# A change to a kernel

A Trainium2 kernel in raw Bass. Each change is traced through the code before it is run; then its result is given, and at the end why.

## The inputs

From the reference program:

~~~python
kernel_name = 'mk_xattn_ffn_d4_seqx_r4_e9e46a'
~~~

The reference program's inputs, by name, type and shape:

~~~text
x: float32 [16, 112, 256]
ctx_1024: float32 [16, 375, 256]
mask_BxS_ik0: int32 [16, 112]
mask_1xSxS2_ff0: float32 [1, 112, 375]
L0_xattn_wq: float32 [256, 256]
L0_xattn_wk: float32 [256, 256]
L0_xattn_wv: float32 [256, 256]
L0_xattn_wo: float32 [256, 256]
L0_xattn_bq: float32 [256]
L0_xattn_bk: float32 [256]
L0_xattn_bv: float32 [256]
L0_xattn_bo: float32 [256]
L0_ffn_Wg: float32 [256, 8]
L0_ffn_W1: float32 [8, 256, 1024]
L0_ffn_b1: float32 [8, 1024]
L0_ffn_W2: float32 [8, 1024, 256]
L0_ffn_b2: float32 [8, 256]
L1_xattn_kernel_q: float32 [1, 1, 256, 256]
L1_xattn_kernel_k: float32 [1, 1, 256, 256]
L1_xattn_kernel_v: float32 [1, 1, 256, 256]
L1_xattn_bias_q: float32 [256]
L1_xattn_bias_k: float32 [256]
L1_xattn_bias_v: float32 [256]
L1_ffn_ln1_g: float32 [256]
L1_ffn_ln1_b: float32 [256]
L1_ffn_Wqkv: float32 [256, 768]
L1_ffn_Wproj: float32 [256, 256]
L1_ffn_ln2_g: float32 [256]
L1_ffn_ln2_b: float32 [256]
L1_ffn_Wgate: float32 [256, 8]
L1_ffn_W1: float32 [8, 256, 1024]
L1_ffn_b1: float32 [8, 1024]
L1_ffn_W2: float32 [8, 1024, 256]
L1_ffn_b2: float32 [8, 256]
L2_xattn_Wq: float32 [256, 1024]
L2_xattn_Wk: float32 [256, 1024]
L2_xattn_Wv: float32 [256, 1024]
L2_xattn_Wo: float32 [1024, 256]
L2_ffn_w_gate: float32 [256, 8]
L2_ffn_b_gate: float32 [8]
L2_ffn_W1: float32 [8, 256, 1024]
L2_ffn_b1: float32 [8, 1024]
L2_ffn_W2: float32 [8, 1024, 256]
L2_ffn_b2: float32 [8, 256]
L3_xattn_W_Query: float32 [256, 1024]
L3_xattn_W_Key: float32 [256, 1024]
L3_xattn_W_Value: float32 [256, 1024]
L3_xattn_W_Output: float32 [1024, 256]
L3_xattn_B_Query: float32 [1024]
L3_xattn_B_Key: float32 [1024]
L3_xattn_B_Value: float32 [1024]
L3_xattn_B_Output: float32 [256]
L3_ffn_router_w: float32 [16, 256]
L3_ffn_router_bias: float32 [16]
L3_ffn_up_proj: float32 [16, 256, 128]
L3_ffn_gate_proj: float32 [16, 256, 128]
L3_ffn_down_proj: float32 [16, 128, 256]
L3_ffn_sh_gate: float32 [256, 256]
L3_ffn_sh_up: float32 [256, 256]
L3_ffn_sh_down: float32 [256, 256]
~~~

## The kernel

This version passes the check below. Parts that the changes do not touch are left out, as marked.

~~~python
from contextlib import ExitStack
import concourse.bass as bass
from concourse import mybir
F32 = mybir.dt.float32
I32 = mybir.dt.int32
U32 = mybir.dt.uint32
BF16 = mybir.dt.bfloat16
F32R = mybir.dt.float32r
ALU = mybir.AluOpType
ACT = mybir.ActivationFunctionType
AX = mybir.AxisListType.X
B, T, D = 16, 112, 256
S, SJ, J = 375, 125, 3
SP = 376
P = 128
DC = D // P
H = 16
HALF = 512
# ... lines 19 to 23 left out
        self.sem, self.start = sem, start
    def at(self, n):
        return n + self.start
    def stage_over(self, n):
        self.start += n
class Batch:
    def __init__(self, i, k):
        self.n = 2 * i + k
        self.half = i + k // 2
        self.par = k % 2
        self.i, self.k = i, k
    def __add__(self, d):
        return Batch(self.i, self.k + d)
def before(b, h, d):
    return (b, h - d) if h >= d else (b + -1, h - d + H)
class Core:
    def __init__(self, nc, ctx):
        self.nc, self.ctx, self.counters = nc, ctx, {}
        self.held, self.times_held = {}, 0
        self.bank = [ctx.enter_context(nc.psum_tensor(f"bank{i}", [P, HALF], F32)) for i in range(8)]
    def keep(self, name, shape, dt=F32):
        return self.ctx.enter_context(self.nc.sbuf_tensor(name, shape, dt))
    def counter(self, name):
        if name not in self.counters:
            start = 0 if name in BY_POOL_DMA else CREDIT
            self.counters[name] = Counter(self.ctx.enter_context(self.nc.semaphore(name)), start)
        return self.counters[name]
# ... lines 51 to 82 left out
def cross_attention(nc, core, name, ctx_in, w, dh, mask=None):
    E = H * dh
    EC = E // P
    NQ = -(-EC // 4)
# ... lines 87 to 89 left out
    NY = 2 if EC > 2 else 1
    YW = D // NY
    G = min(H, HALF // dh)
    NG = H // G
    scale = float(dh) ** -0.5
# ... lines 95 to 103 stand in the diff
    first_pieces = ["L0", "L1", "Q0", "Q1", "K0", "K1", "K2", "K3", "K4", "K5", "K6", "K7",
# ... lines 105 to 111 stand in the diff
    with ctx:
        def sb(n, shape, dt=F32):
            return ctx.enter_context(nc.sbuf_tensor(f"{name}_{n}", shape, dt))
        if wide:
            wq, wo, v = core.held["wq"], core.held["wo"], (core.held["v0"], core.held["v1"])
            wk, wv = v[0][:, 0:DC, :], v[1][:, 0:DC, :]
            wk_hi, wk_lo, wv_hi, wv_lo = (sb(n, [P, DC, E], F32R) for n in ("wk_hi", "wk_lo", "wv_hi", "wv_lo"))
# ... lines 119 to 133 stand in the diff
            v = [sb(f"v{i}", [P, J, E]) for i in range(2)]
            ctxT = [sb(f"ctxT{i}", [P, DC, S]) for i in range(2)]
            q = [sb(f"q{i}", [P, H, T]) for i in range(2)]
            kT = [sb(f"kT{i}", [P, EC, S]) for i in range(2)]
# ... lines 138 to 144 left out
        if wide:
            inverse = [sb(f"inverse{i}", [T, H]) for i in range(2)]
            weighed = core.counter("weighed")
# ... lines 148 to 151 left out
        if biased:
            bq, bk, bv = (sb(n, [P, EC]) for n in ("bq", "bk", "bv"))
            bo = sb("bo", [1, D])
        if mask:
# ... lines 156 to 162 left out
            barred_ready = core.counter("barred_ready")
        weights = core.counter("weights")
        ctx_here = [core.counter(f"ctx_here{i}") for i in range(2)]
        var_ready = core.counter("var_ready")
        rstd_ready = core.counter("rstd_ready")
# ... lines 168 to 172 left out
        probsT_ready = core.counter("probsT_ready")
        pv_done = core.counter("pv_done")
        o_ready = core.counter("o_ready")
        setup_done = core.counter("setup_done")
        cums = core.counter("cums")
# ... lines 178 to 184 stand in the diff
        def pieces_at(h, b_first, b_last):
            for p in order.get(h, []):
                if p[0] in "OY":
                    if not b_first:
                        yield p, -1
# ... lines 190 to 211 stand in the diff
            lasts = [p for p in every if p[0] in "OY"]
            before_ = [(lasts[-2], -1), (lasts[-1], -1)]
            out = {}
            for n, p in enumerate(tail):
                out[p] = (n % 2, before_[n % 2])
# ... lines 217 to 228 left out
        with nc.Block() as block:
            @block.sync
            def _(sp):
                if not wide:
                    for dst, src in ((wq, w["wq"]), (wk, w["wk"]), (wv, w["wv"]), (wo, w["wo"])):
                        sp.dma_start(dst[:, :, :], src).then_inc(weights.sem, 16)
                if biased:
                    for dst, src in ((bq, w["bq"]), (bk, w["bk"]), (bv, w["bv"]), (bo, w["bo"])):
                        sp.dma_start(dst[:, :], src).then_inc(weights.sem, 16)
# ... lines 238 to 245 left out
                if wide:
                    def load_wide(b):
                        sp.dma_start(ctxT[:, :, 0:S], ctx_in[bass.ds(b.n, 1)].rearrange("a p c s -> p (a c) s"))\
                            .then_inc(ctx_here[0].sem, 16)
# ... lines 250 to 277 stand in the diff
                with sp.Fori(0, (B - 2) // 2) as i:
                    for k in (2, 3):
# ... lines 280 to 284 left out
            def _(pe):
                def piece(p, b, slot):
# ... lines 287 to 290 left out
                    bank, m = ring[at], int(p[1])
# ... lines 292 to 294 left out
                    elif p[0] == "Q":
                        pe.wait_ge(taken["L"].sem, taken["L"].at(count("L1", b)))
# ... lines 297 to 302 left out
                    elif p[0] == "K" and wide:
                        pe.wait_ge(ctx_split.sem, ctx_split.at(b.n + 1))
# ... lines 305 to 308 left out
                    elif p[0] == "V" and wide:
                        pe.wait_ge(ctx_split.sem, ctx_split.at(b.n + 1))
# ... lines 311 to 327 left out
                    elif p[0] == "O":
                        pe.wait_ge(o_ready.sem, o_ready.at(NG * b.n + NG))
# ... lines 330 to 333 left out
                    else:
                        if wide:
                            pe.wait_ge(o_ready.sem, o_ready.at(NG * b.n + NG))
                        else:
                            pe.wait_ge(taken["O"].sem, taken["O"].at(count("O%d" % (NOT - 1), b)))
                        for c in range(EC):
                            ins = pe.matmul(bank[0:T, 0:YW], oT[:, c, :], wo[:, c, m * YW:(m + 1) * YW],
                                            start=(c == 0), stop=(c == EC - 1 and not biased))
                        if biased:
                            ins = pe.matmul(bank[0:T, 0:YW], core.ones[0:1, 0:T], bo[0:1, m * YW:(m + 1) * YW],
                                            start=False, stop=True)
# ... lines 345 to 359 stand in the diff
                        pe.wait_ge(taken["Q"].sem, taken["Q"].at(NQ * b.n + NQ))
                        pe.wait_ge(taken["K"].sem, taken["K"].at(EC * b.n + EC))
                        pe.wait_ge(barred_ready.sem, barred_ready.at(b.n + 1))
                    pe.matmul(psS[h % 2][0:T, 0:S], core.ident_b[0:T, 0:T], barred[b.par][:, :],
                              start=True, stop=False)
                    pe.matmul(psS[h % 2][0:T, 0:S], q[b.par][:, h, :], kT[b.par][:, h * dh // P, :],
                              start=False, stop=True).then_inc(scored.sem, 1)
# ... lines 367 to 377 stand in the diff
                    pe.wait_ge(probsT_ready.sem, probsT_ready.at(H * b.n + h + 2))
# ... lines 379 to 386 stand in the diff
                                            v[b.par][0:SJ, j, (h + i) * dh:(h + i + 1) * dh], probsT[(h + i) % NB][:, j, :],
                                            start=(j == 0), stop=(j == J - 1))
                    ins.then_inc(pv_done.sem, 1)
                def values(b, h):
                    pe.wait_ge(probsT_ready.sem, probsT_ready.at(H * b.n + h + 1))
                    if h == 0:
                        pe.wait_ge(taken["V"].sem, taken["V"].at(NV * b.n + NV))
                    if h % G == 0:
                        pe.wait_ge(o_ready.sem, o_ready.at(NG * b.n + h // G - 1))
                    bank = psO[(b.par * NG + h // G) % 2]
                    for j in range(J):
                        ins = pe.matmul(bank[0:T, h % G * dh:(h % G + 1) * dh], probsT[h % 2][:, j, :],
                                        v[b.par][0:SJ, j, h * dh:(h + 1) * dh], start=(j == 0), stop=(j == J - 1))
                    ins.then_inc(pv_done.sem, 1)
                def heads(b, b_first, b_last, split_next=True):
                    where = slots(b_first)
                    for h in range(H):
# ... lines 404 to 411 stand in the diff
                            at, (prior, pd) = where[p] if not b_last else last_where[p]
                            piece(p, b + d, (at, (prior, b + pd)))
                def first(b):
                    where = first_slots()
                    for p in first_pieces:
                        if wide and p in ("K0", "V0"):
                            pe.wait_ge(w_split.sem, w_split.at("KV".index(p[0]) + 1))
                        at, prior = where[p]
# ... lines 420 to 425 stand in the diff
                        pair_values(b, H - 2)
                    else:
                        turn(b, H - 1)
                        values(b, H - 2)
                        values(b, H - 1)
                    where = last_slots()
# ... lines 432 to 442 stand in the diff
                        .then_inc(cums.sem, 1)
                    pe.wait_ge(setup_done.sem, setup_done.at(2))
                run(heads, first, lambda *_: None, tail, pe)
            @block.scalar
            def _(act):
                act.preload_act_table(ACT.Exp)
                act.wait_ge(weights.sem, weights.at(16 * nweights))
                def take(p, b, at):
                    bank, m = ring[at], int(p[1])
                    if p[0] in "YQ":
                        return
                    act.wait_ge(made[p[0]].sem, made[p[0]].at(count(p, b)))
# ... lines 455 to 464 stand in the diff
                            ins = act.activation(kT[b.par][:, m, :], bank[:, 0:S], ACT.Identity, bias=bk[:, m:m + 1])
                        else:
                            ins = act.activation(kT[b.par][:, m, :], bank[:, 0:S], ACT.Copy)
# ... lines 468 to 470 left out
                    else:
# ... lines 472 to 476 left out
                        else:
                            ins = act.activation(oT[:, cs[0]:cs[-1] + 1, :],
                                                 bank[:, 0:len(cs) * T].rearrange("p (c t) -> p c t", t=T), ACT.Copy)
                    ins.then_inc(taken[p[0]].sem, 1)
# ... lines 481 to 487 stand in the diff
                    tails = [p for p in every if p[0] in "OY"]
                    for h in range(H):
                        if wide and not (b_first and h < lag):
                            take_probsT(*before(b, h, lag))
# ... lines 492 to 495 left out
                        for p, d in pieces_at(h, b_first, b_last):
                            take(p, b + d, where[p][0] if not b_last else tails.index(p) % 2)
                def first(b):
                    where = first_slots()
                    for p in first_pieces:
# ... lines 501 to 508 stand in the diff
                run(heads, first, None, tail, act)
            @block.gpsimd
            def _(pool):
# ... lines 512 to 515 left out
                def weigh(b, h):
                    pool.wait_ge(exped.sem, exped.at(H * b.n + h + 1))
                    pool.tensor_tensor(inverse[b.par][:, h:h + 1], sums[b.par][:, h:h + 1], core.neg_one[0:T, :], ALU.pow)
                    pool.drain()
                    pool.tensor_scalar(probs[h % NB][:, :], probs[h % NB][:, :], inverse[b.par][:, h:h + 1], None, ALU.mult)\
                        .then_inc(weighed.sem, 1)
# ... lines 522 to 530 stand in the diff
                with pool.Fori(0, B - 1) as i:
                    pool.wait_ge(var_ready.sem, var_ready.at(i + 2))
# ... lines 533 to 535 left out
            def _(dve):
                def x_of(b):
                    return core.x[:, bass.ds(b.n, 1), :].rearrange("t a d -> t (a d)")
                def normalise_start(b):
# ... lines 540 to 543 left out
                    dve.tensor_scalar(stats[:, 8:9], stats[:, 7:8], 1e-5, None, ALU.add).then_inc(var_ready.sem, 1)
# ... lines 545 to 548 left out
                def bar(b):
                    dve.tensor_scalar(barred[b.par][:, :], keys[:, :], last_key[:, bass.ds(b.n, 1)], NEG,
                                      ALU.is_gt, ALU.mult).then_inc(barred_ready.sem, 1)
                def take(p, b, at):
                    bank, m = ring[at], int(p[1])
# ... lines 554 to 567 stand in the diff
                        xb = core.x[:, bass.ds(b.n, 1), m * YW:(m + 1) * YW].rearrange("t a d -> t (a d)")
                        ins = dve.tensor_tensor(xb, bank[0:T, 0:YW], xb, ALU.add)
                    elif EC > 2:
                        cs = range(4 * m, min(4 * m + 4, EC))
                        src = bank[:, 0:len(cs) * T].rearrange("p (c t) -> p c t", t=T)
# ... lines 573 to 589 left out
                def split_ctx(b):
# ... lines 591 to 593 left out
                    dve.tensor_tensor(ctx_lo[b.par][:, :, :], ctxT[:, :, :], ctx_hi[b.par][:, :, :].bitcast(F32),
                                      ALU.subtract).then_inc(ctx_split.sem, 1)
                def high_queries(b, m):
                    dve.drain()
                    for i in range(2):
                        rows = slice(i * dh, (i + 1) * dh)
                        dve.tensor_copy(q_hh[b.par][rows, 8 * m + i:8 * m + 8:2, :], q[rows, :, :])
                def low_queries(b, m):
                    dve.drain()
                    for i in range(2):
                        rows = slice(i * dh, (i + 1) * dh)
                        ins = dve.tensor_tensor(q_ll[b.par][rows, 8 * m + i:8 * m + 8:2, :], q[rows, :, :],
                                                q_hh[b.par][rows, 8 * m + i:8 * m + 8:2, :].bitcast(F32), ALU.subtract)
                    ins.then_inc(q_split.sem, 1)
                def head_max(b, h):
                    dve.wait_ge(scored.sem, scored.at(H * b.n + h + 1))
                    dve.tensor_reduce(negmax[b.par][:, h:h + 1], psS[h % 2][0:T, 0:S], AX, ALU.max,
                                      negate=True).then_inc(maxed.sem, 1)
# ... lines 612 to 622 stand in the diff
                                          ALU.add).then_inc(o_ready.sem, 1)
                    else:
                        dve.tensor_copy(oT[:, cs, :], src).then_inc(o_ready.sem, 1)
                def divide(b, g):
# ... lines 627 to 629 left out
                    dve.wait_ge(pv_done.sem, pv_done.at(H * b.n + (g + 1) * G))
                    dve.reciprocal(inverse[:, g * G:(g + 1) * G], sums[b.par][:, g * G:(g + 1) * G])
                    dve.drain()
                    bank = psO[(b.par * NG + g) % 2]
                    dve.tensor_tensor(o[:, g * G * dh:(g + 1) * G * dh].rearrange("t (h e) -> t h e", e=dh),
                                      bank[0:T, 0:G * dh].rearrange("t (h e) -> t h e", e=dh),
                                      inverse[:, g * G:(g + 1) * G].unsqueeze(2).broadcast_to([T, G, dh]),
                                      ALU.mult).then_inc(o_ready.sem, 1)
                def heads(b, b_first, b_last, split_next=True):
                    where = slots(b_first)
                    tails = [p for p in every if p[0] in "OY"]
                    for h in range(H):
# ... lines 642 to 659 stand in the diff
                        if wide and not b_last:
                            if h == 8 and split_next:
# ... lines 662 to 687 left out
                if wide:
                    for whole, low, high in ((wk, wk_lo, wk_hi), (wv, wv_lo, wv_hi)):
                        dve.tensor_copy(high[:, :, :], whole)
                        dve.drain()
                        dve.tensor_tensor(low[:, :, :], whole, high[:, :, :].bitcast(F32), ALU.subtract)\
                            .then_inc(w_split.sem, 1)
# ... lines 694 to 697 left out
                if mask:
                    dve.tensor_copy(stepsf[:, :], steps[:, :]).then_inc(setup_done.sem, 1)
                    dve.wait_ge(cums.sem, cums.at(1))
                    dve.tensor_copy(last_key[:, :], psS[0][0:T, 0:B]).then_inc(setup_done.sem, 1)
                dve.drain()
                run(heads, first, None, tail, dve)
        weights.stage_over(16 * nweights)
        if wide:
# ... lines 706 to 715 stand in the diff
        for s in (var_ready, rstd_ready, normed_ready):
            s.stage_over(B)
        for s in (scored, maxed, exped, turned, probsT_ready):
# ... lines 719 to 730 left out
def normalise_start(dve, stats, src, var_ready):
# ... lines 732 to 735 left out
    dve.tensor_scalar(stats[:, 8:9], stats[:, 7:8], 1e-5, None, ALU.add).then_inc(var_ready.sem, 1)
# ... lines 737 to 742 left out
def route(nc, core, name, w, E, topk, how, tile):
    affine = "g" in w
    src = core.held["y"] if affine else core.x
    biased = "bg" in w
# ... lines 747 to 751 left out
    with ctx:
        def sb(n, shape, dt=F32):
            return ctx.enter_context(nc.sbuf_tensor(f"{name}_route_{n}", shape, dt))
# ... lines 755 to 763 left out
        logits, logits2, eq1, eq2, both, scratch = (sb(n, [T, B, E]) for n in
                                                    ("logits", "logits2", "eq1", "eq2", "both", "scratch"))
# ... lines 766 to 783 left out
        var_ready = core.counter("var_ready")
        rstd_ready = core.counter("rstd_ready")
# ... lines 786 to 808 left out
        GROUPS, GB = 2, B // 2
        with nc.Block() as block:
            @block.sync
            def _(sp):
                for dst, s in loads:
                    sp.dma_start(dst[tuple([slice(None)] * len(dst.shape))], s).then_inc(weights.sem, 16)
# ... lines 815 to 835 left out
            def _(pe):
                pe.wait_ge(weights.sem, weights.at(16 * len(loads)))
                def turn(b):
                    pe.wait_ge(normed_ready.sem, normed_ready.at(b + 1))
                    if b >= 4:
                        pe.wait_ge(taken_L.sem, taken_L.at(b - 3))
                    for k in range(DC):
                        ins = pe.transpose(psL[b % 4][:, k * T:(k + 1) * T], h_all[:, b, k * P:(k + 1) * P],
                                           core.ident[0:T, 0:T])
                    ins.then_inc(made_L.sem, 1)
# ... lines 846 to 864 left out
            def _(act):
# ... lines 866 to 868 left out
                for b in range(B):
# ... lines 870 to 872 left out
                    if affine:
                        for k in range(DC):
                            ins = act.activation(turned(b)[:, k, :], psL[b % 4][:, k * T:(k + 1) * T], ACT.Identity,
                                                 bias=shift[:, k:k + 1], scale=gain[:, k:k + 1])
# ... lines 877 to 883 left out
            def _(dve):
# ... lines 885 to 896 left out
                for g in range(GROUPS):
                    v.wait_ge(rstd_ready.sem, rstd_ready.at(g + 1))
                    for b in range(g * GB, (g + 1) * GB):
                        v.tensor_scalar(h_all[:, b, :], src[:, b, :], moments[:, b, 0:1], rstd[:, b:b + 1],
                                        ALU.subtract, ALU.mult).then_inc(normed_ready.sem, 1)
# ... lines 902 to 924 left out
                v.tensor_tensor(scratch[:, :, :], logits[:, :, :], over_e(m1), ALU.subtract).then_inc(to_exp.sem, 1)
                if topk == 2:
# ... lines 927 to 930 left out
                    v.tensor_tensor(both[:, :, :], eq1[:, :, :], eq2[:, :, :], ALU.add).then_inc(to_count.sem, 1)
# ... lines 932 to 1026 left out
def expert_tiles(nc, core, name, w, tile, NT, func, dynamic):
# ... lines 1028 to 1032 left out
    with ctx:
        def sb(n, shape, dt=F32):
            return ctx.enter_context(nc.sbuf_tensor(f"{name}_{n}", shape, dt))
# ... lines 1036 to 1055 left out
        def rows(dram, t):
            return dram[bass.ds(t.n * tile, tile), :].rearrange("(c p) d -> p c d", p=CW)
        with nc.Block() as block:
            @block.sync
            def _(sp):
                def store(t):
                    sp.dma_start(rows(slots_out, t), ys[t.par][:, :, :]).then_inc(stored[t.par].sem, 16)
# ... lines 1063 to 1106 left out
            def _(pe):
                def turn(t):
                    pe.wait_ge(x_here[t.par].sem, x_here[t.par].at(16 * t.half + 16))
                    pe.wait_ge(xT_taken.sem, xT_taken.at(t.n))
                    for k in range(DC):
                        for c in range(CH):
                            ins = pe.transpose(psX[k][:, c * CW:(c + 1) * CW], xs[t.par][:, c, k * P:(k + 1) * P],
                                               core.ident[0:CW, 0:CW])
                    ins.then_inc(xT_made.sem, 1)
# ... lines 1116 to 1137 left out
            def _(act):
                act.preload_act_table(func)
                def take_xT(t):
                    act.wait_ge(xT_made.sem, xT_made.at(t.n + 1))
                    for k in range(DC):
                        if affine:
                            ins = act.activation(xT[:, k, :], psX[k][:, 0:tile], ACT.Identity,
                                                 bias=shift[:, k:k + 1], scale=gain[:, k:k + 1])
# ... lines 1146 to 1182 left out
def combine(nc, core, name, topk, next_loads=()):
# ... lines 1184 to 1217 left out
def dense_experts(nc, core, name, w, NE):
    GT, GB = 4 * T, 4
    NG = B // GB
    ctx = ExitStack()
    with ctx:
        def sb(n, shape, dt=F32):
            return ctx.enter_context(nc.sbuf_tensor(f"{name}_{n}", shape, dt))
# ... lines 1225 to 1235 left out
        with nc.Block() as block:
# ... lines 1237 to 1291 left out
            def _(dve):
# ... lines 1293 to 1297 left out
                def add(e, g):
# ... lines 1299 to 1320 left out
def relu_attention(nc, core, name, ctx_in, w):
    scale = float(D) ** -0.5
    ctx = ExitStack()
    with ctx:
        def sb(n, shape, dt=F32):
            return ctx.enter_context(nc.sbuf_tensor(f"{name}_{n}", shape, dt))
        wq, wk, wv = (sb(n, [P, DC, D]) for n in ("wq", "wk", "wv"))
        bq, bk, bv = sb("bq", [P, DC]), sb("bk", [P, DC]), sb("bv", [1, D])
# ... lines 1329 to 1339 left out
        var_ready = core.counter("var_ready")
        rstd_ready = core.counter("rstd_ready")
# ... lines 1342 to 1345 left out
        taken = {c: core.counter(f"taken_{c}") for c in "LQKVY"}
        loads = [(wq, w["wq"]), (wk, w["wk"]), (wv, w["wv"]), (bq, w["bq"]), (bk, w["bk"]), (bv, w["bv"]),
                 (maskT, w["maskT"])]
        psL, psQ, psK, psV, psS, psY = (core.bank[0], core.bank[1], core.bank[2:4], core.bank[4:6], core.bank[6],
# ... lines 1350 to 1357 left out
        with nc.Block() as block:
# ... lines 1359 to 1383 left out
                    pe.wait_ge(taken["K"].sem, taken["K"].at(DC * b.n))
# ... lines 1385 to 1388 left out
                        ins.then_inc(made["K"].sem, 1)
# ... lines 1390 to 1417 left out
                    pe.wait_ge(taken["K"].sem, taken["K"].at(DC * b.n + DC))
# ... lines 1419 to 1444 left out
                        act.wait_ge(made["K"].sem, made["K"].at(DC * b.n + (c + 1)))
                        act.activation(kT[b.par][:, c, :], psK[c][:, 0:S], ACT.Relu, bias=bk[:, c:c + 1])\
                            .then_inc(taken["K"].sem, 1)
# ... lines 1448 to 1473 left out
            def _(dve):
# ... lines 1475 to 1482 left out
                def heads(b, last):
# ... lines 1484 to 1488 left out
                    src = psS[0:SJ, 0:J * T].rearrange("p (j t) -> p j t", t=T)
# ... lines 1490 to 1506 left out
def self_attention(nc, core, name, w):
    HG, G = 4, 4
    ctx = ExitStack()
    with ctx:
        def sb(n, shape, dt=F32):
            return ctx.enter_context(nc.sbuf_tensor(f"{name}_{n}", shape, dt))
# ... lines 1513 to 1532 left out
        var_ready = core.counter("var_ready")
        rstd_ready = core.counter("rstd_ready")
# ... lines 1535 to 1537 left out
        probsT_ready, pv_done = core.counter("probsT_ready"), core.counter("pv_done")
        o_ready = core.counter("o_ready")
        qk_made, rope_done = core.counter("qkv_made"), core.counter("rope_done")
# ... lines 1541 to 1543 left out
        taken = {c: core.counter(f"taken_{c}") for c in "LVOY"}
# ... lines 1545 to 1547 left out
        psS, psT, psO = core.bank[4:6], core.bank[6], core.bank[7]
# ... lines 1549 to 1556 left out
        with nc.Block() as block:
            @block.sync
            def _(sp):
                for dst, s in loads:
                    sp.dma_start(dst[tuple([slice(None)] * len(dst.shape))], s).then_inc(weights.sem, 16)
# ... lines 1562 to 1568 left out
            def _(pe):
# ... lines 1570 to 1578 left out
                def project_qk(b):
                    pe.wait_ge(taken["L"].sem, taken["L"].at(b.n + 1))
                    pe.wait_ge(rope_done.sem, rope_done.at(b.n))
# ... lines 1582 to 1591 left out
                def turn_rotated(b, before_):
                    pe.wait_ge(rope_done.sem, rope_done.at(b.n + 1))
# ... lines 1594 to 1609 left out
                def turn(b, g):
                    pe.wait_ge(exped.sem, exped.at(HG * b.n + (g + 1)))
                    for h in range(G):
                        ins = pe.transpose(psT[0:T, h * T:(h + 1) * T], probs[g % 2][:, h, :], core.ident[0:T, 0:T])
                    ins.then_inc(turned.sem, 1)
                def values(b, g):
                    pe.wait_ge(probsT_ready.sem, probsT_ready.at(HG * b.n + (g + 1)))
                    if g == 0:
                        pe.wait_ge(taken["V"].sem, taken["V"].at(b.n + 1))
                        pe.wait_ge(o_ready.sem, o_ready.at(b.n))
# ... lines 1620 to 1624 left out
                def turn_outputs(b, after):
                    pe.wait_ge(o_ready.sem, o_ready.at(b.n + 1))
# ... lines 1627 to 1680 left out
            def _(act):
                act.preload_act_table(ACT.Exp)
                act.wait_ge(weights.sem, weights.at(16 * len(loads)))
                def take_tokens(b):
                    act.wait_ge(made["L"].sem, made["L"].at(b.n + 1))
                    for k in range(DC):
                        ins = act.activation(hT[:, k, :], psL[:, k * T:(k + 1) * T], ACT.Identity,
                                             bias=shift[:, k:k + 1], scale=gain[:, k:k + 1])
                    ins.then_inc(taken["L"].sem, 1)
                def take_values(b):
                    act.wait_ge(made["V"].sem, made["V"].at(b.n + 1))
                    act.activation(v[b.par][:, :], psV[0:T, 0:D], ACT.Copy).then_inc(taken["V"].sem, 1)
# ... lines 1693 to 1700 left out
                def exps(b, g):
                    act.wait_ge(maxed.sem, maxed.at(HG * b.n + (g + 1)))
                    for h in range(G):
                        at = G * g + h
                        ins = act.activation(probs[g % 2][:, h, :], psS[g % 2][0:T, h * T:(h + 1) * T], ACT.Exp,
                                             bias=negmax[b.par][:, at:at + 1], accum_out=sums[b.par][:, at:at + 1])
                    ins.then_inc(exped.sem, 1)
                def take_probsT(b, g):
                    act.wait_ge(turned.sem, turned.at(HG * b.n + (g + 1)))
                    act.activation(probsT[g % 2][:, :, :], psT[0:T, 0:G * T].rearrange("p (h t) -> p h t", t=T),
                                   ACT.Copy).then_inc(probsT_ready.sem, 1)
# ... lines 1712 to 1742 left out
            def _(dve):
# ... lines 1744 to 1757 left out
                def rotate(b):
# ... lines 1759 to 1766 left out
                    dve.tensor_tensor(turned_q[:, :, :], turned_q[:, :, :], turned_by[:, :, :], ALU.add)\
                        .then_inc(rope_done.sem, 1)
# ... lines 1769 to 1781 left out
                def divide(b):
# ... lines 1783 to 1785 left out
                    dve.tensor_tensor(o[:, :].rearrange("t (h e) -> t h e", e=16),
                                      psO[0:T, 0:D].rearrange("t (h e) -> t h e", e=16),
                                      inverse[:, :].unsqueeze(2).broadcast_to([T, H, 16]), ALU.mult)\
                        .then_inc(o_ready.sem, 1)
                def add(b):
                    dve.wait_ge(made["Y"].sem, made["Y"].at(b.n + 1))
                    y, x = batch_row(core.held["y"], b), batch_row(core.x, b)
                    dve.tensor_tensor(y, psR[0:T, 0:D], y, ALU.add).then_inc(taken["Y"].sem, 1)
# ... lines 1794 to 1845 left out
        core = Core(nc, ctx)
        core.start_sem = ctx.enter_context(nc.semaphore("start_sem"))
        core.x = core.keep("x", [T, B, D])
        core.ident = core.keep("ident", [P, P])
        core.ident_b = core.keep("ident_b", [P, P], BF16)
        core.neg_half = core.keep("neg_half", [P, 1])
        core.neg_one = core.keep("neg_one", [P, 1])
        core.ones = core.keep("ones", [P, P])
        core.gate = core.keep("gate", [T, 2, B])
        core.slot_in, core.slot_out = core.keep("slot_in", [T, 2, B], U32), core.keep("slot_out", [T, 2, B], U32)
        core.eid = core.keep("eid", [1, 40], I32)
        core.filled_sem = ctx.enter_context(nc.semaphore("filled_sem"))
        core.zeroed_sem = ctx.enter_context(nc.semaphore("zeroed_sem"))
        core.slots_in = nc.dram_tensor("slots_in", [4 * B * T, D], F32, kind="Internal").ap()
        core.slots_out = nc.dram_tensor("slots_out", [TILES["L0"] * TILE, D], F32, kind="Internal").ap()
        core.consts, core.tiles = a, TILES
# ... lines 1862 to 1872 left out
TILES = {"L0": (2 * B * T - 8) // TILE + 8, "L1": 8, "L2": (B * T - 8) // TILE + 8}
BY_POOL_DMA = ["scattered"] + [f"gathered{r}" for r in range(8)]
SIGNALS = (["start_loaded", "stored", "weights", "ctx_here0", "ctx_here1", "var_ready", "rstd_ready", "normed_ready",
# ... lines 1876 to 1882 stand in the diff
    l3 = {n: a["L3_" + n] for n in ("wq", "wk", "wv", "wo", "bq", "bk", "bv", "bo")}
    m = {n: a[n] for n in ("steps", "upto", "keys", "headmask")}
# ... lines 1885 to 1892 left out
    def held(tensors, *steps):
        with ExitStack() as ctx:
            for n, shape in tensors.items():
                core.times_held += 1
                core.held[n] = ctx.enter_context(nc.sbuf_tensor(f"{n}_{core.times_held}", shape, F32))
# ... lines 1898 to 1902 left out
    def combine_and_attend(name, topk, next_name, w):
# ... lines 1904 to 1909 left out
        E = 64 * H
# ... lines 1911 to 1914 left out
    route_L1, tiles_L1 = sparse("L1", f1, 2, "cap", CAPACITY, ACT.Gelu, False)
# ... lines 1916 to 1923 left out
                        tiles_L1, lambda: combine_and_attend("L1", 2, "L2", l2)),
# ... lines 1925 to 1930 left out
def lay_out(inputs):
    import numpy as np
    def rows(w):
# ... lines 1934 to 2006 left out
~~~

## The check

Each version is built for the chip and then run in the instruction-level simulator with its race detector on. The run must end, and the outputs must be finite and agree with the reference within bounds. A version can fail by a data race, a semaphore race, a deadlock, NaN or inf, wrong values, a read of memory that it has not written, or a refusal by the build. The simulator fills memory that was never written with NaN and refuses most reads of bytes that still belong to an earlier tile.

## Change 1, to the kernel above

~~~diff
--- before.py
+++ after.py
@@ -95,9 +95,9 @@
     biased = "bk" in w
     wide = EC > 2
     if wide:
-        order = {0: ["V0"], 1: ["K0"], 2: ["V1"], 3: ["K1"], 4: ["V2"], 5: ["K2", "Y0"], 6: ["L0", "L1"],
-                 7: ["Y1"], 8: ["K3"], 9: ["K4", "K5"], 10: ["Q0"], 11: ["V3"], 12: ["Q1"],
-                 13: ["K6", "K7"], 14: ["V4"], 15: ["V5"]}
+        order = {0: ["K0", "K1"], 1: ["K2"], 2: ["L0", "L1", "K3"], 3: ["V0"], 4: ["V1"], 5: ["K4"], 6: ["Y0"],
+                 7: ["V2"], 8: ["Y1"], 9: ["K5"], 10: ["Q0"], 11: ["V3"], 12: ["Q1"], 13: ["V4"],
+                 14: ["K6"], 15: ["V5", "K7"]}
     else:
         order = {0: ["K0"], 2: ["K1"], 5: ["O0"], 7: ["Y0", "L0", "L1"], 9: ["Q0"], 10: ["V0"],
                  12: ["V1"], 14: ["V2"]}
@@ -105,7 +105,7 @@
                     "V0", "V1", "V2", "V3", "V4", "V5"]
     every = [p for ps in order.values() for p in ps]
     first_pieces = [p for p in first_pieces if p in every]
-    lag = 2 if wide else 1
+    lag = 3 if wide else 1
     NB = 4 if wide else 2
     per_batch = {"L": 2, "Q": NQ, "K": EC, "V": NV, "O": 0 if wide else NOT, "Y": NY}
     ctx = ExitStack()
@@ -119,15 +119,15 @@
             ctxT = sb("ctxT", [P, DC, SP])
             ctx_hi = [sb(f"ctx_hi{i}", [P, DC, SP], F32R) for i in range(2)]
             ctx_lo = [sb(f"ctx_lo{i}", [P, DC, SP], F32R) for i in range(2)]
-            keys_hl = [sb(f"keys_hl{i}", [P, H, SP], F32R) for i in range(2)]
+            keys_hi, keys_lo = ([sb(f"{n}{i}", [P, EC, SP], F32R) for i in range(2)] for n in ("keys_hi", "keys_lo"))
             q_hh = [sb(f"q_hh{i}", [P, H, T], F32R) for i in range(2)]
             q_ll = [sb(f"q_ll{i}", [P, H, T], F32R) for i in range(2)]
+            q_zeroed = core.counter("q_zeroed")
             q = sb("q", [P, 4, T])
             w_split = core.counter("w_split")
             ctx_split = core.counter("ctx_split")
             k_high = core.counter("k_high")
             q_split = core.counter("q_split")
-            q_copied = [core.counter(f"q_copied{m}") for m in range(NQ)]
         else:
             wq, wk, wv = (sb(n, [P, DC, E]) for n in ("wq", "wk", "wv"))
             wo = sb("wo", [P, EC, D])
@@ -178,7 +178,12 @@
         made = {c: core.counter(f"made_{c}") for c in "LQKVOY"}
         taken = {c: core.counter(f"taken_{c}") for c in "LQKVOY"}
         nweights = 4 + (4 if biased else 0) + (4 if mask else 0)
-        psS, psT, psO, ring = core.bank[0:2], core.bank[2:4], core.bank[4:6], core.bank[6:8]
+        if wide:
+            psS, psT, psO, ring = core.bank[0:2], core.bank[2:3], core.bank[3:4], core.bank[4:8]
+        else:
+            psS, psT, psO, ring = core.bank[0:2], core.bank[2:4], core.bank[4:6], core.bank[6:8]
+        def own_bank(p):
+            return wide and p[0] == "K"
         def count(piece, b):
             n = per_batch[piece[0]]
             return b.n * n + (int(piece[1]) + 1)
@@ -190,22 +195,31 @@
                 elif not b_last:
                     yield p, 1
         def slots(b_first):
-            last_two = first_pieces[-2:] if b_first else every[-2:]
+            last_two = [p for p in (first_pieces if b_first else every) if not own_bank(p)][-2:]
             before_ = [(last_two[0], 0), (last_two[1], 0)]
             out, n = {}, 0
             for h in range(H):
                 for p, d in pieces_at(h, b_first, False):
+                    m = int(p[1])
+                    if own_bank(p):
+                        out[p] = (2 + m % 2, ("K%d" % ((m - 2) % EC), d if m >= 2 else d - 1))
+                        continue
                     out[p] = (n % 2, before_[n % 2])
                     before_[n % 2] = (p, d)
                     n += 1
             assert n % 2 == 0
             return out
         def first_slots():
-            out, before_ = {}, [None, None]
-            for n, p in enumerate(first_pieces):
+            out, before_, n = {}, [None, None], 0
+            for p in first_pieces:
+                m = int(p[1])
+                if own_bank(p):
+                    out[p] = (2 + m % 2, ("K%d" % (m - 2), 0) if m >= 2 else None)
+                    continue
                 out[p] = (n % 2, before_[n % 2])
                 before_[n % 2] = (p, 0)
-            assert len(first_pieces) % 2 == 0
+                n += 1
+            assert n % 2 == 0
             return out
         def last_slots():
             tail = [p for p in every if p[0] in "OY"]
@@ -250,28 +264,11 @@
                     def next_ctx(b):
                         sp.wait_ge(ctx_split.sem, ctx_split.at(b.n))
                         load_wide(b)
-                    def copy_queries(b):
-                        for m in range(NQ):
-                            sp.wait_ge(q_split.sem, q_split.at(NQ * b.n + (m + 1)))
-                            for part in (q_hh, q_ll):
-                                for i in range(2):
-                                    rows, other = slice(i * dh, (i + 1) * dh), slice((1 - i) * dh, (2 - i) * dh)
-                                    heads_ = slice(8 * m + i, 8 * m + 8, 2)
-                                    sp.dma_start(part[b.par][other, heads_, :].bitcast(F32),
-                                                 part[b.par][rows, heads_, :].bitcast(F32)).then_inc(q_copied[m].sem, 16)
                     load_wide(Batch(0, 0))
                     next_ctx(Batch(0, 1))
-                    next_ctx(Batch(0, 2))
-                    copy_queries(Batch(0, 0))
-                    next_ctx(Batch(0, 3))
-                    copy_queries(Batch(0, 1))
-                    with sp.Fori(0, (B - 4) // 2) as i:
-                        next_ctx(Batch(i, 4))
-                        copy_queries(Batch(i, 2))
-                        next_ctx(Batch(i, 5))
-                        copy_queries(Batch(i, 3))
-                    copy_queries(Batch(0, B - 2))
-                    copy_queries(Batch(0, B - 1))
+                    with sp.Fori(0, (B - 2) // 2) as i:
+                        next_ctx(Batch(i, 2))
+                        next_ctx(Batch(i, 3))
                     return
                 load(Batch(0, 0))
                 load(Batch(0, 1))
@@ -345,15 +342,17 @@
                     ins.then_inc(made[p[0]].sem, 1)
                 def scores(b, h):
                     if wide:
-                        at, c = h * dh % P, h * dh // P
-                        if c % 4 == 0 and at == 0:
-                            pe.wait_ge(q_copied[c // 4].sem, q_copied[c // 4].at(64 * b.n + 64))
-                        if at == 0:
+                        c = h // 2
+                        if h % 8 == 0:
+                            pe.wait_ge(q_split.sem, q_split.at(NQ * b.n + h // 8 + 1))
+                        if h % 2 == 0:
                             pe.wait_ge(taken["K"].sem, taken["K"].at(EC * b.n + (c + 1)))
                         pe.wait_ge(exped.sem, exped.at(H * b.n + h - 1))
-                        pe.matmul(psS[h % 2][0:T, 0:SP], q_hh[b.par][:, h, :], keys_hl[b.par][:, h, :],
+                        pe.matmul(psS[h % 2][0:T, 0:SP], q_hh[b.par][:, h, :], keys_hi[b.par][:, c, :],
                                   start=True, stop=False)
-                        pe.matmul(psS[h % 2][0:T, 0:SP], q_ll[b.par][:, h, :], keys_hl[b.par][:, h, :],
+                        pe.matmul(psS[h % 2][0:T, 0:SP], q_hh[b.par][:, h, :], keys_lo[b.par][:, c, :],
+                                  start=False, stop=False)
+                        pe.matmul(psS[h % 2][0:T, 0:SP], q_ll[b.par][:, h, :], keys_hi[b.par][:, c, :],
                                   start=False, stop=True).then_inc(scored.sem, 1)
                         return
                     if h == 0:
@@ -367,11 +366,11 @@
                 def turn(b, h):
                     if wide:
                         pe.wait_ge(weighed.sem, weighed.at(H * b.n + h + 1))
-                        pe.wait_ge(probsT_ready.sem, probsT_ready.at(H * b.n + h - 1))
+                        pe.wait_ge(probsT_ready.sem, probsT_ready.at(H * b.n + h))
                     else:
                         pe.wait_ge(exped.sem, exped.at(H * b.n + h + 1))
                     for j in range(J):
-                        ins = pe.transpose(psT[h % 2][0:SJ, j * T:(j + 1) * T],
+                        ins = pe.transpose(psT[h % len(psT)][0:SJ, j * T:(j + 1) * T],
                                            probs[h % NB][:, j * SJ:(j + 1) * SJ], core.ident[0:T, 0:T])
                     ins.then_inc(turned.sem, 1)
                 def pair_values(b, h):
@@ -379,8 +378,8 @@
                     if h == 0:
                         pe.wait_ge(taken["V"].sem, taken["V"].at(NV * b.n + NV))
                     if h % G == 0:
-                        pe.wait_ge(o_ready.sem, o_ready.at(NG * b.n + h // G - 1))
-                    bank, at = psO[(b.par * NG + h // G) % 2], h % G // 2 * T
+                        pe.wait_ge(o_ready.sem, o_ready.at(NG * b.n + h // G))
+                    bank, at = psO[0], h % G // 2 * T
                     for j in range(J):
                         for i in range(2):
                             ins = pe.matmul(bank[i * dh:(i + 1) * dh, at:at + T],
@@ -404,8 +403,8 @@
                         scores(b, h)
                         if not (b_first and h < lag):
                             turn(*before(b, h, lag))
-                        if wide and h % 2 == 0 and not (b_first and h < 4):
-                            pair_values(*before(b, h, 4))
+                        if wide and h % 2 == 1 and not (b_first and h < 5):
+                            pair_values(*before(b, h, 5))
                         if not wide and not (b_first and h < 2):
                             values(*before(b, h, 2))
                         for p, d in pieces_at(h, b_first, b_last):
@@ -420,6 +419,7 @@
                         piece(p, b, (at, prior and (prior[0], b)))
                 def tail(b):
                     if wide:
+                        turn(b, H - 3)
                         turn(b, H - 2)
                         pair_values(b, H - 4)
                         turn(b, H - 1)
@@ -432,11 +432,14 @@
                     for p in [p for p in every if p[0] in "OY"]:
                         at, (prior, d) = where[p]
                         piece(p, b, (at, (prior, b + d)))
-                last_where, prior_ = {}, [(every[-2], 0), (every[-1], 0)]
+                closing = [p for p in every if not own_bank(p)][-2:]
+                last_where, prior_ = {}, [(closing[0], 0), (closing[1], 0)]
                 for n, p in enumerate([p for p in every if p[0] in "OY"]):
                     last_where[p] = (n % 2, prior_[n % 2])
                     prior_[n % 2] = (p, -1)
                 pe.wait_ge(weights.sem, weights.at(16 * nweights))
+                if wide:
+                    pe.wait_ge(q_zeroed.sem, q_zeroed.at(1))
                 if mask:
                     pe.wait_ge(setup_done.sem, setup_done.at(1))
                     pe.matmul(psS[0][0:T, 0:B], upto[:, :], stepsf[:, :], start=True, stop=True)\
@@ -455,10 +458,8 @@
                     if p[0] == "L":
                         ins = act.activation(hT[:, m, :], bank[:, 0:T], ACT.Copy)
                     elif p[0] == "K" and wide:
-                        for i in range(2):
-                            rows = slice(i * dh, (i + 1) * dh)
-                            act.activation(keys_hl[b.par][rows, 2 * m + i, :], bank[rows, 0:SP], ACT.Identity,
-                                           bias=bk[rows, m:m + 1] if biased else 0.0).then_inc(k_high.sem, 1)
+                        act.activation(keys_hi[b.par][:, m, :], bank[:, 0:SP], ACT.Identity,
+                                       bias=bk[:, m:m + 1] if biased else 0.0).then_inc(k_high.sem, 1)
                         return
                     elif p[0] == "K":
                         if biased:
@@ -481,7 +482,7 @@
                 def take_probsT(b, h):
                     act.wait_ge(turned.sem, turned.at(H * b.n + h + 1))
                     act.activation(probsT[h % NB][:, :, :],
-                                   psT[h % 2][0:SJ, 0:J * T].rearrange("p (j t) -> p j t", t=T), ACT.Copy)\
+                                   psT[h % len(psT)][0:SJ, 0:J * T].rearrange("p (j t) -> p j t", t=T), ACT.Copy)\
                         .then_inc(probsT_ready.sem, 1)
                 def heads(b, b_first, b_last, split_next=True):
                     where = slots(b_first)
@@ -501,8 +502,8 @@
                         take(p, b, where[p][0])
                 def tail(b):
                     if wide:
-                        take_probsT(b, H - 2)
-                        take_probsT(b, H - 1)
+                        for h in range(H - lag, H):
+                            take_probsT(b, h)
                     where = last_slots()
                     for p in [p for p in every if p[0] in "OY"]:
                         take(p, b, where[p][0])
@@ -522,9 +523,14 @@
                 def heads(b, b_first, b_last, split_next=True):
                     for h in range(H):
                         weigh(b, h)
-                        if h == 2 and not b_last:
+                        if h == 0 and not b_last:
                             rstd(b + 1)
                 if wide:
+                    for part in q_hh + q_ll:
+                        for i in range(2):
+                            ins = pool.memset(part[i * dh:(i + 1) * dh, 1 - i::2, :].bitcast(F32), 0.0)
+                    ins.then_inc(q_zeroed.sem, 1)
+                    pool.drain()
                     run(heads, rstd, None, lambda b: None, pool)
                     return
                 rstd(Batch(0, 0))
@@ -554,14 +560,11 @@
                     if p[0] not in ("YQK" if wide else "YQ"):
                         return
                     if p[0] == "K":
-                        for i in range(2):
-                            dve.wait_ge(k_high.sem, k_high.at(2 * EC * b.n + 2 * m + i + 1))
-                            rows, other = slice(i * dh, (i + 1) * dh), slice((1 - i) * dh, (2 - i) * dh)
-                            ins = dve.scalar_tensor_tensor(
-                                out=keys_hl[b.par][other, 2 * m + i, :], in0=bank[rows, 0:SP],
-                                scalar=bk[rows, m:m + 1] if biased else 0.0,
-                                in1=keys_hl[b.par][rows, 2 * m + i, :].bitcast(F32), op0=ALU.add, op1=ALU.subtract)
-                        ins.then_inc(taken["K"].sem, 1)
+                        dve.wait_ge(k_high.sem, k_high.at(EC * b.n + m + 1))
+                        dve.scalar_tensor_tensor(
+                            out=keys_lo[b.par][:, m, :], in0=bank[:, 0:SP], scalar=bk[:, m:m + 1] if biased else 0.0,
+                            in1=keys_hi[b.par][:, m, :].bitcast(F32), op0=ALU.add, op1=ALU.subtract)\
+                            .then_inc(taken["K"].sem, 1)
                         return
                     dve.wait_ge(made[p[0]].sem, made[p[0]].at(count(p, b)))
                     if p[0] == "Y":
@@ -612,11 +615,11 @@
                 def take_probsT(b, h):
                     dve.wait_ge(turned.sem, turned.at(H * b.n + h + 1))
                     dve.tensor_copy(probsT[h % 2][:, :, :],
-                                    psT[h % 2][0:SJ, 0:J * T].rearrange("p (j t) -> p j t", t=T))\
+                                    psT[h % len(psT)][0:SJ, 0:J * T].rearrange("p (j t) -> p j t", t=T))\
                         .then_inc(probsT_ready.sem, 1)
                 def take_o(b, g):
                     dve.wait_ge(pv_done.sem, pv_done.at(H // 2 * b.n + (g + 1) * G // 2))
-                    src = psO[(b.par * NG + g) % 2][:, 0:G // 2 * T].rearrange("p (c t) -> p c t", t=T)
+                    src = psO[0][:, 0:G // 2 * T].rearrange("p (c t) -> p c t", t=T)
                     cs = slice(g * G // 2, (g + 1) * G // 2)
                     if biased:
                         dve.tensor_tensor(oT[:, cs, :], src, bv[:, cs].unsqueeze(2).broadcast_to([P, G // 2, T]),
@@ -642,18 +645,18 @@
                         head_max(b, h)
                         if not wide and not (b_first and h < 1):
                             take_probsT(*before(b, h, 1))
-                        if h == 1 and not b_last:
+                        if h == (0 if wide else 1) and not b_last:
                             normalise_start(b + 1)
-                        if h == 3 and not b_first:
+                        if h == (4 if wide else 3) and not b_first:
                             divide(b + -1, NG - 1)
-                        if h == 4 and not b_last:
+                        if h == (1 if wide else 4) and not b_last:
                             normalise_end(b + 1)
                         if h == 6 and mask and not b_last:
                             bar(b + 1)
                         if wide and not b_last and h in (12, 14):
                             low_queries(b + 1, (h - 12) // 2)
                             dve.drain()
-                        if NG == 2 and h == 11:
+                        if NG == 2 and h == 12:
                             divide(b, 0)
                         for p, d in pieces_at(h, b_first, b_last):
                             take(p, b + d, where[p][0] if not b_last else tails.index(p) % 2)
@@ -706,10 +709,9 @@
             ctx_here[0].stage_over(16 * B)
             w_split.stage_over(2)
             ctx_split.stage_over(B)
-            k_high.stage_over(2 * B * EC)
+            k_high.stage_over(B * EC)
             q_split.stage_over(B * NQ)
-            for s in q_copied:
-                s.stage_over(64 * B)
+            q_zeroed.stage_over(1)
         else:
             for s in ctx_here:
                 s.stage_over(16 * B // 2)
@@ -1876,7 +1878,7 @@
             "scored", "maxed", "exped", "turned", "probsT_ready", "pv_done", "o_ready", "setup_done", "cums",
             "scattered", "w_here0", "w_here1", "y_stored0", "y_stored1"]
            + [f"{m}_{c}" for m in ("made", "taken") for c in "LQKVOYGH"] + [f"gathered{r}" for r in range(8)]
-           + ["qkv_made", "rope_done", "barred_ready", "w_split", "ctx_split", "k_high", "q_split", "weighed", "q_copied0", "q_copied1"])
+           + ["qkv_made", "rope_done", "barred_ready", "w_split", "ctx_split", "k_high", "q_split", "weighed", "q_zeroed"])
 def STAGES(nc, core, a):
     l0 = {n: a["L0_" + n] for n in ("wq", "wk", "wv", "wo", "bq", "bk", "bv", "bo")}
     l2 = {n: a["L2_" + n] for n in ("wq", "wk", "wv", "wo")}
~~~

### Trace

1. The diff in order.
   - `order`: K pieces move to h=0,0,1,2,5,9,14,15, V0 to h=3, L0/L1 to h=2, Y0/Y1 to h=6/8.
   - `lag` goes from 2 to 3.
   - `keys_hl` becomes `keys_hi`/`keys_lo`. `q_zeroed` is added and `q_copied` removed.
   - Wide banks: psS 0-1, psT 2, psO 3, ring 4-7.
   - `slots` and `first_slots` give K ring slots 2 and 3.
   - SP drops the query copies.
   - `scores` has three matmuls. `turn`, `pair_values` and the PE tail are rescheduled.
   - ACT and DVE K takes, `take_probsT` and `take_o` are changed.
   - Pool adds the zeroing memsets and moves `rstd` to h=0.
   - DVE normalise and divide positions move.
   - `stage_over` and `SIGNALS` follow.

2. Space. The old keys were 2 x 16 x 376 x 4 = 48128 bytes per partition. The new ones are 4 x 8 x 376 x 4 = 48128. No growth, and the banks total 2+1+1+4 = 8.

3. Are the ring slots consistent across batches? The non-K order is L0 L1 V0 V1 Y0 V2 Y1 Q0 V3 Q1 V4 V5, twelve pieces, so V4 is on slot 0 and V5 on slot 1. Without Y there are ten pieces, again V4 on 0 and V5 on 1. `first_slots` gives L0 L1 Q0 Q1 V0..V5, with V4 on 0 and V5 on 1. Each next L0 therefore has prior V4 of batch b on slot 0, and L1 has prior V5 on slot 1. On the last batch Y0 waits V4 and Y1 waits V5 through `closing`, then the tail Ys wait the earlier Ys. The even-count asserts hold.

4. K slots: K0 has prior K6 with d-1 = 0, K1 has K7, and K2 has K0 with d=1. The K order is ascending, so `taken["K"]` counts match. At h=0 of batch b, K1 waits K7 of batch b, which DVE takes at h=15 of b-1 after ACT's K7 at the same h. Neither needs a later PE step.

5. Are the keys overwritten while read? ACT writes `keys_hi[(b+1).par]` after made K0, issued after scores (b,0), hence after scores (b-1,15). The Trainium skill's TensorE page says matmuls complete in program order. DVE writes `keys_lo` after `k_high.at(EC * b.n + m + 1)`, and ACT now adds one per piece. For b=0, m=7 that is 8 of 8. `k_high.stage_over(B * EC)` agrees.

6. Is one psT bank safe? `turn(b,h)` waits `probsT_ready.at(H * b.n + h)`, so every earlier turn has been taken. At h=3 of batch 0, turn 0 waits at(0). At h=4, turn 1 waits at(1), which ACT's take at its h=3 gives. ACT's h=3 take waits only turn 0. No cycle.

7. Is one psO bank safe? With dh=64, G=8 and NG=2. `pair_values` runs at odd h for h-5: h=1 gives 12, h=3 gives 14, h=5 gives 0, h=11 gives 6, h=13 gives 8, h=15 gives 10. Pair 0 of b waits `o_ready.at(2b)`, met by `divide(b-1,1)` at DVE h=4, whose values finish at PE h=3. Pair 8 waits `at(2b+1)`, met by `divide(b,0)` at DVE h=12, which needs pair 6 from PE h=11. The shift from 11 to 12 also applies where NG is 2 only; a narrow layer with dh=16 has G=16 and NG=1. Lines 627 to 629, which route `divide` to `take_o`, are left out.

8. probs and probsT, four buffers each. Exp h overwrites probs of h-4, whose turn ran at PE h-1 and which ACT took at its h-1. The probsT take of h-3 overwrites h-7: its pair was read at PE head h-2 for odd h, or h-3 for even h, both before turn(h-3). In the tail, turn 13, turn 14, pair 12, turn 15, pair 14 follow. Take 15 overwrites 11, read by pair 10 at h=15. ACT's tail takes 13, 14, 15 in that order. Every pair's `at(h+2)` can be reached.

9. Does V0 at h=3 overwrite v still in use? `v[(b+1).par]` was last read by pair (b-1,14), issued at h=3 just before V0. ACT writes only after made V0, so it is ordered.

10. oT and hT. Y0 at h=6 waits `o_ready.at(NG*b.n+NG)` for b-1, met at DVE h=4. `divide(b,0)` at h=12 rewrites oT after DVE itself took Y1 at h=8. L at h=2 needs normed_ready from DVE h=1, which needs `rstd(b+1)` at Pool h=0, which needs var_ready from DVE h=0. Pool's weigh 0 needs only exp 0. hT's last readers, Q1 at h=12, precede.

11. Context splits. K0 at h=0 waits `ctx_split.at(b.n+1)`, the condition V0 had at h=0 before. SP loads 0, 1, then 2..15 for i = 0..6, each after `ctx_split.at(b.n)`. The lines calling `split_ctx` are left out and unchanged.

12. Zero halves. Head 2c+i has its queries in rows i*64 on. The memset zeroes rows i*64 of heads `1 - i::2`, exactly the complement, in all four tiles. With `keys_hi[:, c]` full, the other head's rows meet zero. The products are hh*hi + hh*lo + ll*hi, the same three large terms as before. No later write touches the zeros.

13. Does `q_zeroed` cover all eight memsets? Only the last increments. The GPSIMD page says a core serves its share in order, and completion waits for all eight cores, idle ones sending a dummy request. So the last completion covers the earlier ones. PE waits `q_zeroed.at(1)` before any piece.

14. Could Pool's memset collide with DVE's first `high_queries`? Within rows 0:64 DVE writes heads 0,2,4,6 and Pool 1,3,..,15. The bytes interleave but never coincide. A detector working by bytes does not object.

15. Is queries-to-scores order kept without the copies? `q_split.at(NQ*b.n + h//8 + 1)` is awaited at h=0 and h=8. DVE increments it after the low write, and the high write precedes it behind a drain. Writing `q_hh[(b+1).par]` comes after scores of b-1. The float32 memset into a float32r tile is a bitcast, as the removed DMA's was. A builder rule on unrounded producers is not shown.

16. Names: `q_zeroed` replaces `q_copied0/1` in `SIGNALS`, and `stage_over(1)` matches one increment.

17. Weighing. No fault stands. The riskiest access is the single psO bank reused at pair 0 and pair 8, closed by `pe.wait_ge(o_ready.sem, o_ready.at(NG * b.n + h // G))` with divides at h=4 and h=12. The interleaved memset leaves a small doubt. The forecast is a pass.

Verdict before the run: it passes the check (chance of passing: 82 in 100).

### Result

The version passed the check.

## Why change 1 passed

A near version failed with a data race:

~~~text
RaceCondition: Serialization hazard (Pool instruction with Q7 core 0 writing SBUF partitions 64-79 then Pool instruction with Q7 core 4 writing SBUF partitions 64-79): the earlier instruction is Pool instruction #213 and engine Pool is only synchronized with Pool instructions through #205 when the current instruction issues; two Q7 cores both reading, or both writing, the same 16 SBUF partitions at the same time can corrupt data and hang the Pool engine (seen on trn2 hardware). Make the Pool engine wait for the earlier instruction's completion before it issues the current one.
Earlier instruction:
[cut]
~~~

From that version to this one:

~~~diff
--- before.py
+++ after.py
@@ -96,7 +96,7 @@
     wide = EC > 2
     if wide:
-        order = {0: ["V0"], 1: ["K0"], 2: ["V1"], 3: ["K1"], 4: ["V2"], 5: ["K2", "L0", "L1"], 6: ["Y0"],
-                 7: ["K3"], 8: ["Y1"], 9: ["K4"], 10: ["Q0"], 11: ["K5"], 12: ["Q1"], 13: ["V3"],
-                 14: ["V4", "K6"], 15: ["V5", "K7"]}
+        order = {0: ["K0", "K1"], 1: ["K2"], 2: ["L0", "L1", "K3"], 3: ["V0"], 4: ["V1"], 5: ["K4"], 6: ["Y0"],
+                 7: ["V2"], 8: ["Y1"], 9: ["K5"], 10: ["Q0"], 11: ["V3"], 12: ["Q1"], 13: ["V4"],
+                 14: ["K6"], 15: ["V5", "K7"]}
     else:
         order = {0: ["K0"], 2: ["K1"], 5: ["O0"], 7: ["Y0", "L0", "L1"], 9: ["Q0"], 10: ["V0"],
@@ -524,5 +524,5 @@
                     for h in range(H):
                         weigh(b, h)
-                        if h == 2 and not b_last:
+                        if h == 0 and not b_last:
                             rstd(b + 1)
                 if wide:
@@ -531,4 +531,5 @@
                             ins = pool.memset(part[i * dh:(i + 1) * dh, 1 - i::2, :].bitcast(F32), 0.0)
                     ins.then_inc(q_zeroed.sem, 1)
+                    pool.drain()
                     run(heads, rstd, None, lambda b: None, pool)
                     return
@@ -645,9 +646,9 @@
                         if not wide and not (b_first and h < 1):
                             take_probsT(*before(b, h, 1))
-                        if h == 1 and not b_last:
+                        if h == (0 if wide else 1) and not b_last:
                             normalise_start(b + 1)
                         if h == (4 if wide else 3) and not b_first:
                             divide(b + -1, NG - 1)
-                        if h == 4 and not b_last:
+                        if h == (1 if wide else 4) and not b_last:
                             normalise_end(b + 1)
                         if h == 6 and mask and not b_last:
~~~

The easiest break is at the seam between the new Pool memsets and Pool's ordinary work. `part[i * dh:(i + 1) * dh, ...]` with `dh` = 64 starts at partition 64 for `i` = 1. Q7 cores are counted from the operand's start partition, so core 0 writes partitions 64-79. A later Pool write starting at partition 0 and reaching those rows uses core 4 for them. Pool program order does not hold one core back for another; the GPSIMD page says consecutive Pool instructions are no barrier. The rule on two cores writing the same 16 partitions comes from the message.

The line that keeps it right is `pool.drain()`, between `ins.then_inc(q_zeroed.sem, 1)` and `run(heads, rstd, ...)`. The near version lacks it, and its message names core 0 then core 4, both on 64-79. The message's span after #205 up to #213 is eight instructions, the number of memsets, so #213 is likely the last one (`q_ll[1]`, `i` = 1). The later instruction is likely in the opening `rstd`, whose body is left out.

Among themselves the memsets are safe: core 0 writes 0-15 in one and 64-79 in the next, so no two cores share partitions. `q_zeroed` guards only PE's reads, not Pool's next write.

On a chip. No chip run of this version is shown, and a pass in the simulator leaves that open.

The trace in hindsight. The forecast was right, but the trace did not close the risk that the near version shows. The gaps are in steps 1, 13 and 14. Step 1 lists the memsets and the moved `rstd` but not `pool.drain()`. Step 13 asks only whether `q_zeroed` covers PE. Step 14 asks only about DVE. None maps Q7 cores from start partition 64 against a start of 0, and step 17 names psO as the riskiest access. The pass settles, for the build, step 15's doubt about the bitcast memset. Steps 7, 10 and 11 rested partly on left-out lines (the `divide` routing, the normalise and `rstd` bodies, the `split_ctx` calls).

To carry over. When a change adds a Pool instruction whose operand starts at a partition other than 0, map its Q7 cores from that start and compare them with the neighbouring Pool instructions on the same partitions; where the cores differ, look for a completion wait or drain between them.
